# A change to a kernel

A Trainium2 kernel in raw Bass. Each change is traced through the code before it is run; then its result is given, and at the end why.

## The inputs

From the reference program:

~~~python
kernel_name = 'mk_early_fusion_d1_tok_img768_r4_8e5db4'
~~~

The reference program's inputs, by name, type and shape:

~~~text
x: float32 [2, 3, 64, 64]
txt: float32 [2, 32, 192]
L0_tok_W0: float32 [64, 48]
L0_tok_b0: float32 [64]
L0_tok_W1: float32 [64, 192]
L0_tok_b1: float32 [64]
L0_tok_W2: float32 [64, 768]
L0_tok_b2: float32 [64]
L0_tok_Wf: float32 [192, 192]
L0_tok_bf: float32 [192]
L0_tok_idx0: int32 [4096]
L0_tok_idx1: int32 [1024]
L0_tok_idx2: int32 [256]
L0_attn_qkv_w: float32 [192, 576]
L0_attn_qkv_b: float32 [576]
L0_attn_proj_w: float32 [192, 192]
L0_attn_proj_b: float32 [192]
L0_attn_fc1_w: float32 [192, 768]
L0_attn_fc1_b: float32 [768]
L0_attn_fc2_w: float32 [768, 192]
L0_attn_fc2_b: float32 [192]
L0_attn_ln1_w: float32 [192]
L0_attn_ln1_b: float32 [192]
L0_attn_ln2_w: float32 [192]
L0_attn_ln2_b: float32 [192]
L0_ffn_gate_w: float32 [32, 192]
L0_ffn_W1: float32 [32, 192, 512]
L0_ffn_b1: float32 [32, 512]
L0_ffn_W2: float32 [32, 512, 512]
L0_ffn_b2: float32 [32, 512]
L0_ffn_W3: float32 [32, 512, 64]
L0_ffn_b3: float32 [32, 64]
L0_ffn_Wl: float32 [32, 64, 192]
L0_ffn_bl: float32 [32, 192]
~~~

## The kernel

This version passes the check below. Parts that the changes do not touch are left out, as marked.

~~~python
from contextlib import ExitStack
import concourse.bass as bass
from concourse import mybir
ALU = mybir.AluOpType
ACT = mybir.ActivationFunctionType
AX_X = mybir.AxisListType.X
F32 = mybir.dt.float32
BF16 = mybir.dt.bfloat16
I32 = mybir.dt.int32
U32 = mybir.dt.uint32
NBATCH, CH, IMG = 2, 3, 64
TXT = 32
EMB = 64
D = 192
# ... lines 15 to 18 left out
E = 32
EHID, BOT = 512, 64
LEVELS = ((1, 5, 6), (2, 3, 24), (4, 1, 96))
TC = 96
NC = NBATCH * NTOK // TC
CPB = NTOK // TC
NT = NBATCH * NTOK
DH = D // 2
# ... lines 27 to 33 stand in the diff
SHARES = ((0, 2), (2, 3), (3, 5), (5, 6))
KV_BANK, Q_BANK, KVS_BANK = (4, 5, 6, 6, 0, 5), (7, 0, 2, 3), (1, 7)
ATTEND_BANK, TURN_BANK = (4, 5, 4, 4, 5, 4), (1, 7, 1, 6, 7, 6)
MAXB = (2 * NT + E * (GROUP - 1)) // GROUP // LANES + 1
NSB = MAXB + 1
SHARED = 11584
FIRST, EARLY = 6, 10
# ... lines 41 to 46 left out
B3_AT, B1_AT, BL_AT, BIASES = EHID, EHID + BOT, 2 * EHID + BOT, 2 * EHID + BOT + D
NUMBER, ACTIVE, SPENT, SPENT_2 = range(4)
X2_SP = 4
LOADED = EARLY + -(-(E - EARLY) // LOADS) * LOADS
# ... lines 51 to 67 left out
def fusion_kernel(nc, a, out):
    rows = nc.dram_tensor("expert_rows", [(MAXB + 3) * SLOTS, D], F32, kind="Internal").ap()
    answers = nc.dram_tensor("expert_answers", [2 * NT + SLOTS, D], F32, kind="Internal").ap()
    dv = dram_views(a)
    out_chunks = out.rearrange("b (c p) d -> (b c) p d", p=TC)
    with ExitStack() as ctx:
        def sb(name, shape, dt=F32):
            return ctx.enter_context(nc.sbuf_tensor(name, shape, dt))
        def sem(name):
            return ctx.enter_context(nc.semaphore(name))
        arena = sb("arena", [128, ARENA])
# ... lines 79 to 98 left out
        routing = until_w2
        until_w3 = carver(ring_end + EXPERT_N * LANES, room)
        bank = [ctx.enter_context(nc.psum_tensor(f"bank{i}", [128, 512], F32)) for i in range(8)]
        ident = sb("ident", [128, 128]); ident_bf = before_tables("ident_bf", [128, 64]).bitcast(BF16)
        iota_slot = before_tables("iota_slot", [128, E])
        iota_lo = iota_slot[:, 0:32]
        neg_part = sb("neg_part", [128, 1])
        all_ones = before_tables("all_ones", [TC, TC // 2]).bitcast(BF16); earlier = before_tables("earlier", [TC, TC // 2]).bitcast(BF16)
        minus_half = sb("minus_half", [128, NC])
        hat1 = early("hat1", [128, NBATCH, NIMG]); hat2 = before_blocks("hat2", [32, NBATCH, NIMG])
        w0T = before_blocks("w0T", [48, EMB]); w1T = before_blocks("w1T", [96, 2, EMB]); wfT = before_blocks("wfT", [EMB, 3, D])
        y1T = before_blocks("y1T", [EMB, 128]); y2T = before_blocks("y2T", [EMB, 32])
        g1 = before_blocks("g1", [128, D]); w0g2 = before_blocks("w0g2", [EMB + 32, D])
        bf_bc = before_blocks("bf_bc", [TC, D]); heads = before_blocks("heads", [DH, DH])
        hat_t = early("hat_t", [128, NBATCH, NIMG])
        off1 = sb("off1", [128, NBATCH]); off2 = sb("off2", [32, NBATCH])
# ... lines 115 to 122 left out
        w0 = early("w0", [EMB, 48]); w1 = early("w1", [EMB, 192]); w2 = early("w2", [EMB, 768])
        wf = early("wf", [DH, 2, D]); gate = early("gate", [E, D])
        eb = before_blocks("eb", [3 * E, BIASES])
        w2T = early("w2T", [96, 8, EMB]); gateT = before_tables("gateT", [DH, 2, E])
        tb = sb("tb", [EMB, 3])
        f0T = early("f0T", [48, 512]); f12T = early("f12T", [96, 4, 128])
        y0T = early("y0T", [EMB + 32, 512])
        h3 = sb("h3", [TC, NC, D]); xT = late("xT", [DH + 1, 2, NT]); x2t = late("x2t", [TC, NC, D])
        h1T = before_blocks("h1T", [128, 6, NT])
        h = before_blocks("h", [TC, NC, D]); an_room = sb("an_room", [128, NC * D]); norm_room = sb("norm_room", [128, NC * D])
        an = an_room[0:TC, :].rearrange("p (c d) -> p c d", c=NC); norm = norm_room[0:TC, :].rearrange("p (c d) -> p c d", c=NC)
        stats = sb("stats", [TC, NC, 6]); mv = sb("mv", [TC, NC, 2])
        var_e = sb("var_e", [TC, NC]); r1 = sb("r1", [TC, NC]); r2 = sb("r2", [TC, NC]); r12 = sb("r12", [TC, NC])
        rt = sb("rt", [TC, NC])
# ... lines 137 to 139 left out
        kvx = attn("kvx", [DH, 4, DH + HPH]); ksum = sb("ksum", [DH, 4])
        ot = attn("ot", [TC, 2, D]); rz = attn("rz", [TC, NC, 2, HPH])
        qkv_proj = before_blocks("qkv_proj", [DH + 1, 8 * D])
        qkv_w = qkv_proj[:, 0:6 * D].rearrange("p (k n) -> p k n", k=2); proj_w = qkv_proj[:, 6 * D:].rearrange("p (k n) -> p k n", k=2)
        eb_rest = qkv_proj[0:3 * E, 0:BIASES]
# ... lines 145 to 151 stand in the diff
        place = routing("place", [TC, NC, E]); placed = routing("placed", [TC, 2, NC, E])
        dest_f = sb("dest_f", [TC, NC, 2]); dest = sb("dest", [TC, NC, 2], I32)
        blk_i = routing("blk_i", [TC, E]).bitcast(I32); active = routing("active", [TC, E])
        upto = routing("upto", [TC, 2, E]); before = routing("before", [TC, E]); due = routing("due", [TC, 2, E])
        part = sb("part", [128, 1]); part_row = sb("part_row", [128, 1]); facts = routing("facts", [TC, 4, E]); fact = sb("fact", [TC, 4], BF16)
        first_loads = before_tables("first_loads", [TC, E]); one_block = before_tables("one_block", [TC, E]); past = routing("past", [TC, E]); owner = routing("owner", [TC, 3, E]); owner_T = sb("owner_T", [3 * E, TC], BF16)
        lap = routing("lap", [1, 3, TC]); lap_2 = an_room[0:1, EHID:EHID + 3 * TC].rearrange("o (m n) -> o m n", m=3)
        slot_row = until_w3("slot_row", [TC, 2 * SLOTS]); hot_slot = until_w3("hot_slot", [TC, NC, 2 * SLOTS])
        number_of = sb("number_of", [1, TC], I32); slot_of = sb("slot_of", [1, 2, TC + LANES], I32); load_of = sb("load_of", [1, LOADED, 3], I32); total = sb("total", [1, 3], I32);
        ring = arena[:, 0:WBUF * EXPERT_N].rearrange("p (s n) -> p s n", n=EXPERT_N)
        ring_2 = sb("ring_2", [128, WBUF_2, EXPERT_N2])
        work = arena[:, WBUF * EXPERT_N:]
        work_w1 = work[:, 0:LANES * W2_AT].rearrange("p (j f) -> p j f", j=LANES)
        work_w2 = work[:, LANES * W2_AT:LANES * EXPERT_N].rearrange("p (j k f) -> p j k f", j=LANES, k=4)
        work_w3 = work[:, LANES * EXPERT_N:LANES * (EXPERT_N + WL_AT)].rearrange("p (j k f) -> p j k f", j=LANES, k=4)
        work_wl = work[0:BOT, LANES * (EXPERT_N + WL_AT):LANES * (EXPERT_N + EXPERT_N2)].rearrange("p (j f) -> p j f", j=LANES)
# ... lines 168 to 174 stand in the diff
        b3_of = sb("b3_of", [BOT, TC])
        base = an
        slot_no = sb("slot_no", [TC, SLOTS], BF16); group_no = sb("group_no", [TC, 2, NC], BF16); in_sb = sb("in_sb", [TC, 2, NC, NSB], BF16)
        of_token = [r[0:TC, EHID + NC * SLOTS // 2:EHID + NC * SLOTS // 2 + NC * 3 * NSB // 2].bitcast(BF16).rearrange("p (c t n) -> p c t n", c=NC, t=3)
                    for r in (an_room, norm_room)]; trash = sb("trash", [SLOTS, 1])
        lo_d = sb("lo_d", [TC, NC, 2], I32); hi_d = sb("hi_d", [TC, NC, 2], I32); lo_b = sb("lo_b", [TC, NC, 2], BF16); hi_b = sb("hi_b", [TC, NC, 2], BF16)
        at_slot = [r[0:TC, EHID:EHID + NC * SLOTS // 2].bitcast(BF16).rearrange("p (c s) -> p c s", c=NC) for r in (an_room, norm_room)]
        answer_f = sb("answer_f", [SLOTS, NSB]); answer_of = sb("answer_of", [SLOTS, NSB], I32); answer_no = sb("answer_no", [SLOTS, 1], I32)
# ... lines 183 to 199 left out
        s_lg = sem("logits_done"); s_an = sem("first_norm_ready"); s_mx = sem("logits_shifted"); s_ex = sem("exp_done"); s_sel = sem("selected")
        s_rk = sem("ranks_done"); s_sched = sem("schedule_ready"); s_bzo = sem("ones_row_set")
        s_dest = sem("row_numbers_ready"); s_fact = sem("facts_ready"); s_tab = sem("tables_spread")
        s_row = sem("slot_numbers_built"); s_hs = sem("slots_onehot_ready")
        s_sc = sem("tokens_scattered"); s_xl = sem("block_loaded"); s_xt = sem("block_turned"); s_xc = sem("block_x_ready")
# ... lines 205 to 211 left out
        s_w1c = sem("work_w1_copied"); s_w2a = sem("work_w2_first_half_by_act"); s_w2d = sem("work_w2_first_half_by_dve")
        s_w2b = sem("work_w2_second_half_by_dve"); s_w2e = sem("work_w2_second_half_by_act"); s_w3c = sem("work_w3_copied"); s_wlc = sem("work_wl_copied")
        s_ld = [sem("even_expert_loaded"), sem("odd_expert_loaded")]
        s_nos = sem("slot_and_group_numbers_built"); s_at = sem("answers_placed"); s_ans = sem("answer_numbers_summed"); s_ansc = sem("answer_numbers_ready"); s_ano = sem("answer_numbers_set")
# ... lines 216 to 220 left out
        def slots(which, at, n, of=0):
            _, found = nc.values_load_multi_w_load_instructions(
                slot_of[0:1, of, bass.ds(at, n)], [which], min_val=0, max_val=(WBUF, WBUF_2)[of] - 1,
                skip_runtime_bounds_check_because="a load's number modulo the length of the ring, worked out by ring_slot")
            return found
        def weights_number(eng, at):
            return eng.value_load(number_of[0:1, bass.ds(at + LANES - 1, 1)], min_val=1, max_val=E)
        def await_weights(eng, number):
            eng.wait_ge(s_kl, number)
            eng.nop(nofuse=True)
        def blocks(eng):
            return eng.value_load(total[0:1, 0:1], min_val=2 * NT // SLOTS, max_val=MAXB)
        def blocks_but(eng, n):
            return eng.value_load(total[0:1, n:n + 1], min_val=2 * NT // SLOTS - n, max_val=MAXB - n)
        def chained(eng, s):
            count = [0]
            def link(ins):
                count[0] += 1
                ins.then_inc(s, 1)
                eng.wait_ge(s, count[0])
# ... lines 241 to 245 left out
        def load_expert(sp, e, s, s2, loaded, before_second):
# ... lines 247 to 257 left out
            sp.dma_start(into_2(0, 128, W3_AT, 4 * BOT), at("L0_ffn_W3").rearrange("o (p k) h -> p o (k h)", k=4)).then_inc(loaded, 16)
            sp.dma_start(into_2(0, BOT, WL_AT, D), at("L0_ffn_Wl").rearrange("o p h -> p o h")).then_inc(loaded, 16)
# ... lines 260 to 262 left out
        def _(sp):
# ... lines 264 to 275 left out
            sp.dma_start(rows.rearrange("(k p) d -> p k d", p=SLOTS),
                         zero[:, :].unsqueeze(1).to_broadcast([SLOTS, MAXB + 3, D])).then_inc(s_zd, 16)
            sp.wait_ge(s_tw, 16 * 9)
            sp.wait_ge(s_aw, 16 * 6)
            sp.wait_ge(s_mw, 16 * 6)
            def tell_loaded(k):
                sp.wait_ge(s_ld[k % 2], (k // 2 + 1) * 16 * LOAD_DMAS)
# ... lines 283 to 290 stand in the diff
                    sp.wait_ge(s_pr, NC)
                load_expert(sp, k, k, k, s_ld[k % 2], lambda: None)
                if k and k != FIRST:
                    tell_loaded(k - 1)
            tell_loaded(EARLY - 1)
            sp.wait_ge(s_zd, 16)
            sp.wait_ge(s_sched, 1)
            found = next_loads(EARLY)
            for k in range(EARLY, E):
                expert, spent, spent_2 = found[(k - EARLY) % LOADS]
                sp.wait_ge(s_w2b, spent)
                sp.nop(nofuse=True)
                sp.wait_ge(s_w2e, spent)
                sp.nop(nofuse=True)
                def wl_copied():
# ... lines 306 to 315 stand in the diff
            sp.nop(nofuse=True)
            for c in range(0, NC, 2):
                load_answers(sp, c)
            for c in range(NC):
                sp.wait_ge(s_fin, c + 1)
                sp.dma_start(out_chunks[c], an[:, c, :]).then_inc(s_out, 16)
            sp.wait_ge(s_out, 16 * NC)
        @block.gpsimd
        def _(pool):
# ... lines 325 to 339 left out
            pool.iota(slot_no[:, :], [[1, SLOTS]], base=0, channel_multiplier=0,
# ... lines 341 to 370 left out
            pool.dma_start(bf_bc[:, :], row(a["L0_tok_bf"]).to_broadcast([TC, D])).then_inc(s_tw, 16)
# ... lines 372 to 382 left out
            pool.dma_start(fc2_bc[:, :], row(a["L0_attn_fc2_b"]).to_broadcast([TC, D])).then_inc(s_mw, 16)
            def rstd(to, variance, first, end):
                return pool.tensor_tensor(to[:, first:end], variance[:, first:end], minus_half[0:TC, first:end], ALU.pow)
# ... lines 386 to 399 left out
            for c in range(NC):
                link(pool.tensor_tensor(base[:, c, :], h[:, c, :], x2t[:, c, :], ALU.add))
                pool.tensor_tensor(base[:, c, :], base[:, c, :], fc2_bc[:, :], ALU.add).then_inc(s_base, 1)
# ... lines 403 to 419 left out
            pool.iota(slot_row[:, :], [[1, 2 * SLOTS]], base=SLOTS, channel_multiplier=0,
                      allow_small_or_imprecise_dtypes=True).then_inc(s_row, 1)
            def scatter_tokens(chunks):
                for c in chunks:
                    for k in range(2):
                        pool.indirect_dma_start(out=rows[:, :], out_offset=bass.IndirectOffsetOnAxis(ap=dest[:, c, k:k + 1], axis=0),
                                                in_=norm[:, c, :], in_offset=None).then_inc(s_sc, 16)
            def spread_owners(b1, at):
                pool.wait_ge(s_b2, b1)
                pool.nop(nofuse=True)
                pool.tensor_copy(own[:, :, :], owner_T[:, bass.ds(at, LANES)].unsqueeze(2).to_broadcast([3 * E, LANES, GROUP])).then_inc(s_own, 1)
            def fetch_wl(b1, at):
                found = slots(mybir.EngineType.Pool, at, LANES, 1)
                await_weights(pool, weights_number(pool, at))
# ... lines 434 to 437 left out
                pool.tensor_copy(own_l[:, :, :], owner_T[:, bass.ds(at, LANES)].unsqueeze(2).to_broadcast([3 * E, LANES, GROUP]))
                for j in range(LANES):
                    ins = pool.tensor_copy(work_wl[:, j, :],
                                           ring_2[0:BOT, bass.ds(found[j], 1), WL_AT:WL_AT + D].rearrange("p o f -> p (o f)"))
# ... lines 442 to 444 left out
            def scatter_answers(b1):
# ... lines 446 to 449 left out
                pool.indirect_dma_start(out=answers[:, :], out_offset=bass.IndirectOffsetOnAxis(ap=answer_no[:, 0:1], axis=0),
                                        in_=by[:, :], in_offset=None).then_inc(s_ys, 16)
            pool.nop(nofuse=True).then_inc(s_yfree, 1)
            pool.nop(nofuse=True).then_inc(s_wlc, 1)
            pool.wait_ge(s_dest, 1)
            scatter_tokens(range(NC - 2))
            pool.wait_ge(s_sched, 1)
# ... lines 457 to 466 stand in the diff
            set_answers(1)
            scatter_answers(1)
            def free_y(stored):
                pool.wait_ge(s_ys, stored * 16)
                pool.nop(nofuse=True).then_inc(s_yfree, 1)
            most = blocks_but(pool, 1)
            with pool.Fori(1, most) as stored:
                b1 = pool.snap(stored + 1)
                at = pool.snap(b1 * LANES)
                spread_owners(pool.snap(b1 + 2), pool.snap(at + LANES))
                fetch_wl(pool.snap(b1 + 1), at)
# ... lines 478 to 480 left out
            free_y(most)
            set_answers(nb)
            scatter_answers(nb)
            pool.wait_ge(s_ys, nb * 16)
            pool.nop(nofuse=True)
        @block.vector
        def _(dve):
# ... lines 488 to 497 left out
            for l, (at, n) in enumerate(((0, 32), (32, 8), (40, 2))):
                w = 1 << LEVELS[l][1]
                last = dve.tensor_tensor(lo_mask[l][:, :, :], iota_lo[:, 0:w].unsqueeze(1).to_broadcast([128, n, w]),
                                         lo_f[:, at:at + n].unsqueeze(2).to_broadcast([128, n, w]), ALU.is_equal)
            link(last)
            dve.tensor_scalar(part[:, :], neg_part[:, :], -1.0, None, ALU.mult)
            dve.tensor_scalar(part_row[:, :], neg_part[:, :], -1.0, float(LANES), ALU.mult, ALU.add)
            dve.tensor_scalar(first_loads[:, :], iota_slot[0:TC, :], float(EARLY) - 0.5, None, ALU.is_lt)
            link(dve.tensor_scalar(one_block[:, :], iota_slot[0:TC, :], FIRST - 0.5, float(GROUP), ALU.is_gt, ALU.mult))
            dve.tensor_tensor(one_block[:, :], one_block[:, :], first_loads[:, :], ALU.mult)
            def ring_slot(to, number, wbuf, lap):
                link(dve.tensor_scalar(lap[:, 0, :], number, wbuf + 0.5, 1.0 / wbuf, ALU.is_gt, ALU.add))
                for m in range(2):
                    link(dve.scalar_tensor_tensor(out=lap[:, m + 1, :], in0=number, scalar=(m + 2) * wbuf + 0.5, in1=lap[:, m, :],
                                                  op0=ALU.is_gt, op1=ALU.add))
                link(dve.scalar_tensor_tensor(out=to, in0=lap[:, 2, :], scalar=-float(wbuf), in1=number, op0=ALU.mult, op1=ALU.add))
            dve.wait_ge(s_off, 3)
            for l, (t, n) in enumerate(((hat1, 64), (hat2, 16))):
                p = t.shape[0]
                link(dve.tensor_scalar(t[:, :, :], hat_t[0:p, :, :], n / NIMG, 0.5 * n / NIMG - 0.5, ALU.mult, ALU.add))
                dve.tensor_scalar(t[:, :, :], t[:, :, :], 0.0, float(n - 1), ALU.max, ALU.min).then_inc(s_hatp, 1)
            for i, (q, l) in enumerate(PAIRS):
# ... lines 520 to 523 left out
                link(dve.tensor_tensor(tmp, bank[6 + i % 2][:, 0:384].rearrange("p (k f w) -> p k f w", k=2, w=w),
                                       lo_mask[l][:, q0:q0 + 2, :].unsqueeze(2).to_broadcast([128, 2, f, w]), ALU.mult))
                dst = feat[l][:, :, :].rearrange("p b (k f) -> p k b f", f=f // 2)[:, q0:q0 + 2]
                src = picked[:, i % 2, :].rearrange("p (k b f w) -> p k b f w", k=2, b=2, w=w)
                dve.tensor_reduce(dst, src, AX_X, ALU.add).then_inc(s_pick, 1)
# ... lines 529 to 532 left out
            dve.tensor_scalar(y1T[:, :], bank[3][0:EMB, 0:128], tb[:, 1:2], None, ALU.add).then_inc(s_yc, 1)
            dve.tensor_scalar(y2T[:, :], bank[3][0:EMB, 128:160], tb[:, 2:3], None, ALU.add).then_inc(s_yc, 1)
            def normalise(dst, src, scale, c):
                return dve.tensor_scalar(dst[:, c, :], src[:, c, :], mv[:, c, 0:1], scale[:, c:c + 1],
                                         ALU.subtract, ALU.mult)
# ... lines 538 to 540 left out
            for c in range(NC):
                m = TC if c % CPB < CPB - 1 else TC - TXT
                dve.wait_ge(s_h, c + 1)
                dve.tensor_tensor(h[0:m, c, :], bank[6 - c % 4 // 2 * 2 + c % 2][0:m, 0:D], bf_bc[0:m, :], ALU.add).then_inc(s_hc, 1)
# ... lines 545 to 553 left out
                if c == CPB:
                    dve.wait_ge(s_r, 1)
                    for c1 in range(CPB):
                        normalise(norm, h, r12, c1).then_inc(s_n, 1)
            variance(rt, EPS, 0, NC).then_inc(s_st, 1)
            dve.wait_ge(s_r, 2)
            for c in range(CPB, NC):
                normalise(norm, h, r12, c).then_inc(s_n, 1)
            def elu_q(i):
# ... lines 563 to 565 left out
                dve.scalar_tensor_tensor(out=qT[:, m, b * NTOK:(b + 1) * NTOK], in0=bank[Q_BANK[i]][0:DH, 0:NTOK], scalar=0.0,
                                         in1=qe[:, i % 2, :], op0=ALU.max, op1=ALU.add).then_inc(s_qc, 1)
            def elu_k(c):
                dve.wait_ge(s_ke, c + 1)
                link(dve.tensor_scalar(ke[:, c % 2, :], ke[:, c % 2, :], 1.0, None, ALU.min))
                dve.scalar_tensor_tensor(out=kt[:, c, :], in0=bank[KV_BANK[c]][0:TC, 0:D], scalar=0.0,
                                         in1=ke[:, c % 2, :], op0=ALU.max, op1=ALU.add).then_inc(s_kc, 1)
            def mask_kv(b):
# ... lines 574 to 576 left out
                dve.tensor_tensor(kvx[:, g, 0:DH], kvp[:, :, 0:DH], heads[:, :].unsqueeze(1).to_broadcast([DH, 2, DH]), ALU.mult).then_inc(s_kvc, 1)
                link(dve.tensor_copy(ksum[:, g], kvp[:, :, DH]))
                one_column = heads[:, :].rearrange("p (h d) -> p h d", d=HEAD)[:, :, 0]
                dve.tensor_tensor(kvx[:, g, DH:DH + HPH], one_column.unsqueeze(1).to_broadcast([DH, 2, HPH]),
                                  ksum[:, g].unsqueeze(2).to_broadcast([DH, 2, HPH]), ALU.mult).then_inc(s_kvc, 1)
# ... lines 582 to 593 left out
            def add_attention(c):
                dve.wait_ge(s_pr, c + 1)
                dve.tensor_tensor(x2t[:, c, :], bank[2 + c % 2][0:TC, 0:D], an[:, c, :], ALU.add).then_inc(s_x2r, 1)
# ... lines 597 to 604 left out
            def normalise_x2(c):
                dve.wait_ge(s_r, NBATCH + 2 + [c < end for _, end in SHARES].index(True))
                normalise(norm, x2t, r2, c).then_inc(s_n, 1)
            elu_k(0)
            dve.wait_ge(s_r, NBATCH + 1)
            for c in range(NC):
                normalise(an, h, r1, c).then_inc(s_an, 1)
# ... lines 612 to 641 left out
            def normalise_h3(c):
                dve.wait_ge(s_r, NBATCH + 1 + len(SHARES) + c + 1)
                normalise(norm, h3, r1, c).then_inc(s_n, 1)
            for c in range(NC):
                dve.wait_ge(s_base, c + 1)
                dve.wait_ge(s_f2, c + 1)
                dve.tensor_tensor(h3[:, c, :], bank[2 + c % 2][0:TC, 0:D], base[:, c, :], ALU.add).then_inc(s_h3, 1)
# ... lines 649 to 667 left out
            def select(c0, c1):
                for k in range(2):
                    last = dve.tensor_tensor(oneh[:, k, c0:c1, :], iota_slot[0:TC, 0:E].unsqueeze(1).to_broadcast([TC, c1 - c0, E]),
                                             topi[:, c0:c1, k:k + 1].to_broadcast([TC, c1 - c0, E]), ALU.is_equal)
                link(last)
                return dve.tensor_tensor(sel[:, c0:c1, :], oneh[:, 0, c0:c1, :], oneh[:, 1, c0:c1, :], ALU.add)
# ... lines 674 to 683 left out
            best = top[:, :, 0:1]
            dve.tensor_tensor(sc[:, :, E:], top[:, :, 0:2], best.to_broadcast([TC, NC, 2]), ALU.subtract)
            for c0, c1 in ((0, CPB), (CPB, NC - 1), (NC - 1, NC)):
                last = dve.tensor_tensor(sc[:, c0:c1, 0:E], bank[SCORE_BANK[c0]][0:TC, c0 * E:c1 * E].rearrange("p (c e) -> p c e", e=E),
                                         best[:, c0:c1, :].to_broadcast([TC, c1 - c0, E]), ALU.subtract)
# ... lines 689 to 691 left out
            rank = bank[5][0:TC, 0:NC * E].rearrange("p (c e) -> p c e", c=NC)
            dve.scalar_tensor_tensor(out=blk_i[:, :], in0=counts, scalar=float(GROUP - 1), in1=one_block[:, :], op0=ALU.add, op1=ALU.max)
            link(dve.scalar_tensor_tensor(out=active[:, :], in0=counts, scalar=0.0, in1=first_loads[:, :], op0=ALU.is_gt, op1=ALU.max))
            link(dve.tensor_scalar(blk_i[:, :], blk_i[:, :], GROUP.bit_length() - 1, None, ALU.logical_shift_right))
            dve.tensor_tensor_scan(upto[:, 1, :], active[:, :], active[:, :], 0.0, ALU.add, ALU.max)
            link(dve.tensor_tensor_scan(upto[:, 0, :], blk_i[:, :], blk_i[:, :], 0.0, ALU.add, ALU.max))
            for r, length in enumerate((WBUF, WBUF_2)):
                dve.scalar_tensor_tensor(out=due[:, r, :], in0=upto[:, 1, :], scalar=float(length), in1=active[:, :], op0=ALU.add, op1=ALU.subtract)
            link(dve.scalar_tensor_tensor(out=before[:, :], in0=upto[:, 0, :], scalar=float(LANES), in1=blk_i[:, :], op0=ALU.add, op1=ALU.subtract))
            dve.tensor_scalar(facts[:, ACTIVE, :], upto[:, 1, :], part[0:TC, 0:1], None, ALU.is_le)
            for t, limit, place_of, count in ((NUMBER, before[:, :], part_row, active), (SPENT, due[:, 0, :], part, blk_i), (SPENT_2, due[:, 1, :], part, blk_i)):
                last = dve.scalar_tensor_tensor(out=facts[:, t, :], in0=limit, scalar=place_of[0:TC, 0:1], in1=count[:, :],
                                                op0=ALU.is_le, op1=ALU.mult)
            link(last)
            with nc.allow_low_precision(reason="whole numbers below 256 are exact in bf16"):
                dve.tensor_reduce(fact[:, :], facts[:, :, :], AX_X, ALU.add).then_inc(s_fact, 1)
            link(dve.tensor_scalar(past[:, :], upto[:, 0, :], part[0:TC, 0:1], None, ALU.is_gt))
            dve.scalar_tensor_tensor(out=owner[:, :, :], in0=before[:, :].unsqueeze(1).to_broadcast([TC, 3, E]), scalar=part_row[0:TC, 0:1],
                                     in1=past[:, :].unsqueeze(1).to_broadcast([TC, 3, E]), op0=ALU.is_le, op1=ALU.mult).then_inc(s_own_m, 1)
            link(dve.scalar_tensor_tensor(out=place[:, :, :], in0=before[:, :].unsqueeze(1).to_broadcast([TC, NC, E]), scalar=float(GROUP),
                                          in1=rank, op0=ALU.mult, op1=ALU.add))
            link(dve.tensor_tensor(placed[:, :, :, :], place[:, :, :].unsqueeze(1).to_broadcast([TC, 2, NC, E]),
                                   oneh[:, :, :, :], ALU.mult))
            link(dve.tensor_reduce(dest_f[:, :, :].rearrange("p c k -> p k c"), placed[:, :, :, :], AX_X, ALU.add))
            dve.tensor_copy(dest[:, :, :], dest_f[:, :, :]).then_inc(s_dest, 1)
            link(dve.tensor_scalar(total[0:1, 0:1], upto[0:1, 0, E - 1:E], float(LANES - 1), None, ALU.add))
            dve.memset(slot_of[0:1, :, TC:], 0)
            link(dve.tensor_scalar(total[0:1, 0:1], total[0:1, 0:1], LANES.bit_length() - 1, None, ALU.logical_shift_right))
            dve.tensor_scalar(total[0:1, 1:2], total[0:1, 0:1], -1.0, None, ALU.add)
            dve.tensor_scalar(total[0:1, 2:3], total[0:1, 0:1], -2.0, None, ALU.add)
            dve.wait_ge(s_tab, 1)
            dve.tensor_scalar(load_of[0:1, :, 0], bank[6][0:1, ACTIVE * TC:ACTIVE * TC + LOADED], float(E - 1), None, ALU.min)
            for t in (SPENT, SPENT_2):
                last = dve.tensor_scalar(load_of[0:1, :, t - 1], bank[6][0:1, t * TC:t * TC + LOADED], float(2 * LANES - 1), None, ALU.add)
            link(last)
            dve.tensor_scalar(load_of[0:1, :, 1:3], load_of[0:1, :, 1:3], LANES.bit_length() - 1, None, ALU.logical_shift_right)
# ... lines 728 to 731 left out
            dve.tensor_copy(own[:, :, :], bank[7][0:3 * E, 0:LANES].unsqueeze(2).to_broadcast([3 * E, LANES, GROUP])).then_inc(s_own, 1)
            dve.tensor_copy(owner_T[:, :], bank[7][0:3 * E, 0:TC]).then_inc(s_own_c, 1)
            dve.wait_ge(s_row, 1)
            def find_slots(i):
                at = slice(i * SLOTS, (i + 1) * SLOTS)
                for c in range(NC):
                    last = dve.tensor_scalar(hot_slot[:, c, at], slot_row[:, at], dest_f[:, c, 0:1], None, ALU.is_equal)
                link(last)
                for c in range(NC):
# ... lines 741 to 754 stand in the diff
                                    src[:, g * 2 * SLOTS:(g + 1) * 2 * SLOTS].rearrange("p (k s) -> p k s", k=2)).then_inc(done[g], 1)
            def copy_h1(b1):
                dve.wait_ge(s_t1, b1)
                dve.nop(nofuse=True)
                copy_turned(bh1T, bank[2], s_h1T)
            def copy_h2(b1):
                dve.wait_ge(s_t2, b1)
                dve.nop(nofuse=True)
                copy_turned(bh2T, bank[3], s_h2T)
# ... lines 764 to 766 left out
            def fetch_w2(found, b1, g, done):
                if b1 is not None:
                    dve.wait_ge((s_w2h, s_w2)[g], b1)
                    dve.nop(nofuse=True)
                for j in range(LANES - 1):
                    ins = copy_w2(found, g, j)
                ins.then_inc(done, 1)
            def fetch_w3(found):
                for j in range(LANES):
                    ins = dve.tensor_copy(work_w3[:, j, :, :].rearrange("p k f -> p (k f)"),
                                          ring_2[:, bass.ds(found[j], 1), W3_AT:W3_AT + 4 * BOT].rearrange("p o f -> p (o f)"))
                ins.then_inc(s_w3c, 1)
            def copy_z(b1):
                dve.wait_ge(s_w3, b1 + 1)
                dve.nop(nofuse=True)
                dve.tensor_copy(bz[:, :], bank[5][:, 0:BOT]).then_inc(s_z, 1)
            def copy_zT(b1, at):
                dve.wait_ge(s_tz, b1)
                dve.nop(nofuse=True)
                dve.tensor_tensor(bzT[0:BOT, :].rearrange("p (j s) -> p j s", j=LANES),
                                  bank[7][0:BOT, 0:SLOTS].rearrange("p (j s) -> p j s", j=LANES),
# ... lines 788 to 807 stand in the diff
            link(dve.tensor_copy(hi_b[:, :, :], hi_d[:, :, :]))
            dve.wait_ge(s_nos, 3)
            for k in range(2):
# ... lines 811 to 826 stand in the diff
            link(dve.scalar_tensor_tensor(out=answer_f[:, :], in0=summed[:, 1, :], scalar=float(TC), in1=answer_f[:, :], op0=ALU.mult, op1=ALU.add))
# ... lines 828 to 834 stand in the diff
                found = slots(mybir.EngineType.DVE, at + LANES, LANES)
                found_2 = slots(mybir.EngineType.DVE, at, LANES, 1)
                number = weights_number(dve, at + LANES)
                copy_h2(b1)
                copy_h1(after)
                copy_z(b1)
                fetch_w3(found_2)
                copy_zT(b1, dve.snap(b * LANES))
                await_weights(dve, number)
                fetch_w2(found, after, 0, s_w2d)
                fetch_w2(found, after, 1, s_w2b)
            found_2 = slots(mybir.EngineType.DVE, dve.snap(most * LANES), LANES, 1)
            copy_h2(most)
            copy_h1(nb)
            copy_z(most)
            fetch_w3(found_2)
            copy_zT(most, dve.snap(most * LANES - LANES))
            copy_h2(nb)
            copy_z(nb)
            copy_zT(nb, dve.snap(most * LANES))
            for c in range(NC):
                dve.wait_ge(s_pk[c], 16)
                link(dve.scalar_tensor_tensor(out=norm[:, c, :], in0=picked_y[c][:, 0, :], scalar=tw[:, c, 0:1],
                                              in1=h3[:, c, :], op0=ALU.mult, op1=ALU.add))
                dve.scalar_tensor_tensor(out=an[:, c, :], in0=picked_y[c][:, 1, :], scalar=tw[:, c, 1:2],
                                         in1=norm[:, c, :], op0=ALU.mult, op1=ALU.add).then_inc(s_fin, 1)
        @block.scalar
        def _(act):
# ... lines 863 to 891 left out
            act.activation(y0T[EMB:EMB + 32, :], hat2[:, :, :].rearrange("p b t -> p (b t)"), ACT.Relu, scale=-1.0,
# ... lines 893 to 898 left out
            act.copy(wfT[:, 2, :], bank[1][0:EMB, 192:384]).then_inc(s_wTc, 1)
            act.wait_ge(s_wT, 3)
            act.copy(w0g2[0:EMB, :], bank[2][0:EMB, 0:D]).then_inc(s_wTc, 1)
            act.copy(wfT[:, 1, :], bank[2][0:EMB, D:2 * D]).then_inc(s_wTc, 1)
# ... lines 903 to 908 left out
            act.activation(y0T[0:EMB, :], bank[2][0:EMB, :], ACT.Identity, bias=tb[:, 0:1]).then_inc(s_yc, 1)
# ... lines 910 to 912 left out
            act.copy(w0g2[EMB:EMB + 32, :], bank[5][0:32, 0:D]).then_inc(s_gc, 1)
# ... lines 914 to 968 left out
            act.activation(sc[:, :, :], sc[:, :, :], ACT.Exp).then_inc(s_ex, 1)
            act.wait_ge(s_ex, 1)
            link(act.activation(gelu_of_one[:, :], ident[0:1, 0:1], ACT.Gelu))
            act.wait_ge(s_sched, 1)
            def load_block(b1):
                act.dma_start(bx[:, :], rows[bass.ds(b1 * SLOTS, SLOTS), :]).then_inc(s_xl, 16)
            def copy_x(b1, x_at):
                act.wait_ge(s_xt, b1)
# ... lines 977 to 980 left out
                ins.then_inc(s_xc, 1)
# ... lines 982 to 1009 left out
            def copy_y(b1):
# ... lines 1011 to 1014 left out
                act.copy(by[:, :], bank[6][0:SLOTS, 0:D]).then_inc(s_by, 1)
# ... lines 1016 to 1018 left out
            await_weights(act, weights_number(act, 0))
# ... lines 1020 to 1027 left out
            await_weights(act, weights_number(act, LANES))
# ... lines 1029 to 1032 left out
            act.wait_ge(s_sc, 16 * 2 * NC)
            act.dma_start(bx[:, :], rows[3 * SLOTS:4 * SLOTS, :]).then_inc(s_xl, 16)
            copy_w2_last(found, 1)
            def fetch_w1(b1, at, y_of):
                found = slots(mybir.EngineType.Activation, at - 1, LANES + 1)
                number = weights_number(act, at)
# ... lines 1039 to 1042 left out
                await_weights(act, number)
# ... lines 1044 to 1049 left out
            nb, most, last_but_two = blocks(act), blocks_but(act, 1), blocks_but(act, 2)
# ... lines 1051 to 1054 left out
            await_weights(act, weights_number(act, 2 * LANES))
# ... lines 1056 to 1071 left out
            act.wait_ge(s_ys, nb * 16)
# ... lines 1073 to 1075 left out
            act.wait_ge(s_xl, most * 16)
            act.nop(nofuse=True)
        @block.tensor
        def _(pe):
# ... lines 1080 to 1152 left out
            pe.matmul(bank[2][0:EMB, :], w0T[:, :], f0T[:, :], start=True, stop=True).then_inc(s_y, 1)
# ... lines 1154 to 1325 left out
            pe.wait_ge(s_fact, 1)
            for t in range(4):
                ins = pe.matmul(bank[6][0:1, t * TC:(t + 1) * TC], fact[:, t:t + 1], ident_bf[0:TC, 0:TC], start=True, stop=True)
            ins.then_inc(s_tab, 1)
            pe.wait_ge(s_own_m, 1)
# ... lines 1331 to 1344 stand in the diff
                for k in range(2):
                    ins = pe.transpose(bank[4][0:(128, EMB)[k], k * SLOTS:(k + 1) * SLOTS], rows_of(bx[:, :], k), ident[:, :])
                ins.then_inc(s_xt, 1)
            def lane(j):
                return slice(j * GROUP, (j + 1) * GROUP)
            def w1_block(b1):
# ... lines 1351 to 1355 left out
                pe.wait_ge(s_xc, b1)
# ... lines 1357 to 1363 left out
            def turn_hidden(b1, hidden, ready, to, done):
                for k in range(4):
# ... lines 1366 to 1368 left out
                    ins = pe.transpose(to[:, k * SLOTS:(k + 1) * SLOTS], hidden[:, k, :], ident[:, :])
                ins.then_inc(done, 1)
            def w2_half(b1, g):
                pe.wait_ge(s_h1T[g], b1)
                pe.nop(nofuse=True)
                if g == 0:
                    pe.wait_ge(s_w2a, b1)
                    pe.nop(nofuse=True)
                    pe.wait_ge(s_w2d, b1)
                    pe.nop(nofuse=True)
                else:
                    pe.wait_ge(s_w2b, b1 + 1)
# ... lines 1381 to 1391 left out
            def w3_block(b1):
                pe.wait_ge(s_w3c, b1 + 1)
                pe.nop(nofuse=True)
                for k in range(4):
# ... lines 1396 to 1398 left out
                    for j in range(LANES):
                        ins = pe.matmul(bank[5][lane(j), 0:BOT], bh2T[:, k, lane(j)], work_w3[:, j, k, :], start=(k == 0), stop=(k == 3))
                ins.then_inc(s_w3, 1)
            def turn_z(b1):
                pe.wait_ge(s_z, b1)
                pe.nop(nofuse=True)
                pe.transpose(bank[7][0:BOT, 0:SLOTS], bz[:, :], ident[:, :]).then_inc(s_tz, 1)
            def wl_block(b1):
# ... lines 1407 to 1413 left out
                for j in range(LANES):
                    ins = pe.matmul(bank[6][lane(j), 0:D], bzT[:, lane(j)], work_wl[:, j, :], start=False, stop=True)
                ins.then_inc(s_wl, 1)
            pe.nop(nofuse=True).then_inc(s_wl, 1)
            pe.nop(nofuse=True).then_inc(s_w3, 1)
            pe.nop(nofuse=True).then_inc(s_b2, 1)
            pe.wait_ge(s_eb, 1)
# ... lines 1421 to 1442 stand in the diff
                turn_block(b1)
                turn_hidden(after, bh1, s_h1, bank[2], s_t1)
                w3_block(b1)
                add_b2(after)
                w2_half(after, 0)
# ... lines 1448 to 1454 stand in the diff
            turn_z(nb)
            wl_block(nb)
_INS = (["x", "txt"] + [f"L0_tok_{n}" for n in ("W0", "b0", "W1", "b1", "W2", "b2", "Wf", "bf", "idx0", "idx1", "idx2")]
        + [f"L0_attn_{n}" for n in ("qkv_w", "qkv_b", "proj_w", "proj_b", "fc1_w", "fc1_b", "fc2_w", "fc2_b",
                                    "ln1_w", "ln1_b", "ln2_w", "ln2_b")]
        + [f"L0_ffn_{n}" for n in ("gate_w", "W1", "b1", "W2", "b2", "W3", "b3", "Wl", "bl")])
# ... lines 1461 to 1475 left out
~~~

## The check

Each version is built for the chip and then run in the instruction-level simulator with its race detector on. The run must end, and the outputs must be finite and agree with the reference within bounds. A version can fail by a data race, a semaphore race, a deadlock, NaN or inf, wrong values, a read of memory that it has not written, or a refusal by the build. The simulator fills memory that was never written with NaN and refuses most reads of bytes that still belong to an earlier tile.

## Change 1, to the kernel above

~~~diff
--- before.py
+++ after.py
@@ -27,7 +27,7 @@
 HPH = D // 2 // 16
 SLOTS = 128
 GROUP = 32
-LOAD_DMAS, LOADS = 5, 4
+LOAD_DMAS, LOADS = 5, 2
 LANES = SLOTS // GROUP
 EPS, EPS_ATTN = 1e-5, 1e-8
 SCORE_BANK = (7, 7, 7, 6, 6, 4)
@@ -145,7 +145,7 @@
         fc1_w = before_blocks("fc1_w", [DH, 2, HID]); fc2_w = before_blocks("fc2_w", [128, 6, D])
         fc1_b = sb("fc1_b", [128, 6]); fc2_bc = before_blocks("fc2_bc", [TC, D])
         lnw = sb("lnw", [DH, 4, 2])
-        sc = routing("sc", [TC, NC, E + 2]); sm = sb("sm", [TC, NC]); top = routing("top", [TC, NC, 8])
+        by_room = sb("by_room", [SLOTS, NC * (E + 2)]); by = by_room[:, 0:D]; sc = by_room[0:TC, :].rearrange("p (c e) -> p c e", c=NC); sm = sb("sm", [TC, NC]); top = routing("top", [TC, NC, 8])
         topi = routing("topi", [TC, NC, 8]).bitcast(U32); tw = sb("tw", [TC, NC, 2])
         tws = sb("tws", [TC, NC]); oneh = routing("oneh", [TC, NC * E]).bitcast(BF16).rearrange("p (k c e) -> p k c e", k=2, c=NC)
         sel = routing("sel", [TC, (NC + 1) * E // 2]).bitcast(BF16).rearrange("p (c e) -> p c e", c=NC + 1)
@@ -168,7 +168,7 @@
         gelu_of_one = sb("gelu_of_one", [1, 1])
         zero = early("zero", [SLOTS, D])
         bx = sb("bx", [SLOTS, D]); bxT = sb("bxT", [128, 3, SLOTS]); bz = sb("bz", [SLOTS, BOT])
-        bzT = sb("bzT", [BOT, SLOTS]); by = sb("by", [SLOTS, D])
+        bzT = sb("bzT", [BOT, SLOTS])
         bh1 = sb("bh1", [SLOTS, 4, 128]); bh2 = norm_room[:, 0:EHID].rearrange("s (k p) -> s k p", k=4)
         bh1T, bh2T = (an_room[:, i * EHID:(i + 1) * EHID].rearrange("p (k s) -> p k s", k=4) for i in range(2))
         eb_bf = sb("eb_bf", [3 * E, BIASES], BF16); own = sb("own", [3 * E, LANES, GROUP], BF16); own_l = sb("own_l", [3 * E, LANES, GROUP], BF16)
@@ -283,8 +283,10 @@
                 sp.nop(nofuse=True).then_inc(s_kl, 1)
             def next_loads(k):
                 _, found = nc.values_load_multi_w_load_instructions(
-                    load_of[0:1, k:k + LOADS, :].rearrange("p o t -> p (o t)"), [mybir.EngineType.SP], min_val=0, max_val=E - 1)
-                return [found[3 * i:3 * i + 3] for i in range(LOADS)]
+                    load_of[0:1, k:k + LOADS, :].rearrange("p o t -> p (o t)"), [mybir.EngineType.SP])
+                return [(nc.s_assert_within(found[3 * i], 0, E - 1, skip_runtime_bounds_check_because="an expert's number, worked out as a rank among all experts"),
+                         nc.s_assert_within(found[3 * i + 1], 0, E - 1),
+                         nc.s_assert_within(found[3 * i + 2], 0, E - 1)) for i in range(LOADS)]
             for k in range(EARLY):
                 if k == FIRST:
                     tell_loaded(k - 1)
@@ -306,10 +308,10 @@
                     sp.wait_ge(s_wlc, spent_2)
                     sp.nop(nofuse=True)
                 load_expert(sp, expert, k % WBUF, k % WBUF_2, s_ld[k % 2], wl_copied)
+                if k > EARLY:
+                    tell_loaded(k - 1)
                 if (k - EARLY) % LOADS == LOADS - 1 and k + 1 < E:
                     found = next_loads(k + 1)
-                if k > EARLY:
-                    tell_loaded(k - 1)
             tell_loaded(E - 1)
             stored = sp.value_load(total[0:1, 0:1], min_val=2 * NT // SLOTS, max_val=MAXB)
             sp.wait_ge(s_ys, stored * 16)
@@ -457,10 +459,10 @@
             pool.wait_ge(s_own_c, 1)
             scatter_tokens(range(NC - 2, NC))
             nb = blocks(pool)
+            spread_owners(2, LANES)
             pool.wait_ge(s_xt, 2)
             pool.wait_ge(s_slot2, 1)
             fetch_wl(1, 0)
-            spread_owners(2, LANES)
             spread_owners(3, 2 * LANES)
             fetch_wl(2, LANES)
             pool.wait_ge(s_ansc, 1)
@@ -741,14 +743,6 @@
                     dve.scalar_tensor_tensor(out=hot_slot[:, c, at], in0=slot_row[:, at], scalar=dest_f[:, c, 1:2], in1=hot_slot[:, c, at],
                                              op0=ALU.is_equal, op1=ALU.add).then_inc(s_hs, 1)
             find_slots(0)
-            dve.wait_ge(s_ex, 1)
-            link(dve.tensor_reduce(sm[:, :], sc[:, :, 0:E], AX_X, ALU.add))
-            link(dve.reciprocal(sm[:, :], sm[:, :]))
-            link(dve.tensor_tensor(tw[:, :, :], sc[:, :, E:], sm[:, :].unsqueeze(2).to_broadcast([TC, NC, 2]), ALU.mult))
-            link(dve.tensor_tensor(tws[:, :], tw[:, :, 0], tw[:, :, 1], ALU.add))
-            link(dve.tensor_scalar(tws[:, :], tws[:, :], 1e-20, None, ALU.add))
-            link(dve.reciprocal(tws[:, :], tws[:, :]))
-            dve.tensor_tensor(tw[:, :, :], tw[:, :, :], tws[:, :].unsqueeze(2).to_broadcast([TC, NC, 2]), ALU.mult)
             def copy_turned(dst, src, done):
                 for g in range(2):
                     dve.tensor_copy(dst[:, 2 * g:2 * g + 2, :],
@@ -788,20 +782,30 @@
                                   b3_of[:, bass.ds(at, LANES)].unsqueeze(2).to_broadcast([BOT, LANES, GROUP]), ALU.add).then_inc(s_zT, 1)
             dve.nop(nofuse=True).then_inc(s_w3c, 1)
             dve.nop(nofuse=True).then_inc(s_w2b, 1)
-            nb, most = blocks(dve), blocks_but(dve, 1)
             found = slots(mybir.EngineType.DVE, 0, 2 * LANES)
             await_weights(dve, weights_number(dve, 0))
             fetch_w2(found, None, 0, s_w2d)
             fetch_w2(found, None, 1, s_w2b)
-            find_slots(1)
             dve.wait_ge(s_b3, 1)
             dve.tensor_copy(b3_of[:, :], bank[5][0:BOT, 0:TC])
-            copy_h1(1)
             ring_slot(slot_of[0:1, 1, 0:TC], bank[6][0:1, NUMBER * TC:(NUMBER + 1) * TC], WBUF_2, lap_2)
             dve.nop(nofuse=True).then_inc(s_slot2, 1)
+            copy_h1(1)
+            find_slots(1)
+            nb, most = blocks(dve), blocks_but(dve, 1)
+            await_weights(dve, weights_number(dve, LANES))
+            dve.wait_ge(s_ex, 1)
+            link(dve.tensor_reduce(sm[:, :], sc[:, :, 0:E], AX_X, ALU.add))
+            link(dve.reciprocal(sm[:, :], sm[:, :]))
+            link(dve.tensor_tensor(tw[:, :, :], sc[:, :, E:], sm[:, :].unsqueeze(2).to_broadcast([TC, NC, 2]), ALU.mult))
+            link(dve.tensor_tensor(tws[:, :], tw[:, :, 0], tw[:, :, 1], ALU.add))
+            link(dve.tensor_scalar(tws[:, :], tws[:, :], 1e-20, None, ALU.add))
+            link(dve.reciprocal(tws[:, :], tws[:, :]))
+            dve.tensor_tensor(tw[:, :, :], tw[:, :, :], tws[:, :].unsqueeze(2).to_broadcast([TC, NC, 2]), ALU.mult)
+            fetch_w2(found[LANES:], 1, 0, s_w2d)
+            fetch_w2(found[LANES:], 1, 1, s_w2b)
             dve.wait_ge(s_xt, 2)
             fetch_w3(slots(mybir.EngineType.DVE, 0, LANES, 1))
-            number = weights_number(dve, LANES)
             dve.tensor_scalar(lo_d[:, :, :], dest[:, :, :], SLOTS - 1, None, ALU.bitwise_and)
             link(dve.tensor_scalar(hi_d[:, :, :], dest[:, :, :], SLOTS.bit_length() - 1, None, ALU.logical_shift_right))
             dve.tensor_copy(lo_b[:, :, :], lo_d[:, :, :])
@@ -811,16 +815,25 @@
                 last = dve.tensor_tensor(in_sb[:, k, :, :], slot_no[:, 0:NSB].unsqueeze(1).to_broadcast([TC, NC, NSB]),
                                          hi_b[:, :, k:k + 1].to_broadcast([TC, NC, NSB]), ALU.is_equal)
             link(last)
-            dve.wait_ge(s_sc, 16 * 2 * NC)
-            for k in range(2):
+            def find_answers(k):
                 dve.tensor_scalar(of_token[k][:, :, 0, :], in_sb[:, k, :, :], part[0:TC, 0:1], None, ALU.mult)
                 dve.tensor_tensor(of_token[k][:, :, 1, :], in_sb[:, k, :, :], group_no[:, k, :].unsqueeze(2).to_broadcast([TC, NC, NSB]), ALU.mult)
                 dve.tensor_copy(of_token[k][:, :, 2, :], in_sb[:, k, :, :])
                 dve.tensor_tensor(at_slot[k], slot_no[:, :].unsqueeze(1).to_broadcast([TC, NC, SLOTS]),
                                   lo_b[:, :, k:k + 1].to_broadcast([TC, NC, SLOTS]), ALU.is_equal).then_inc(s_at, 1)
-            await_weights(dve, number)
-            fetch_w2(found[LANES:], 1, 0, s_w2d)
-            fetch_w2(found[LANES:], 1, 1, s_w2b)
+            found = slots(mybir.EngineType.DVE, 2 * LANES, LANES)
+            found_2 = slots(mybir.EngineType.DVE, LANES, LANES, 1)
+            dve.wait_ge(s_sc, 16 * 2 * NC)
+            find_answers(1)
+            copy_h2(1)
+            copy_h1(2)
+            find_answers(0)
+            copy_z(1)
+            fetch_w3(found_2)
+            copy_zT(1, 0)
+            await_weights(dve, weights_number(dve, 2 * LANES))
+            fetch_w2(found, 2, 0, s_w2d)
+            fetch_w2(found, 2, 1, s_w2b)
             dve.wait_ge(s_ans, 1)
             summed = bank[7][:, 0:3 * NSB].rearrange("s (t n) -> s t n", t=3)
             link(dve.tensor_copy(answer_f[:, :], summed[:, 0, :]))
@@ -828,7 +841,7 @@
             link(dve.scalar_tensor_tensor(out=answer_f[:, :], in0=summed[:, 2, :], scalar=trash[:, 0:1], in1=answer_f[:, :], op0=ALU.mult, op1=ALU.subtract))
             link(dve.tensor_scalar(answer_f[:, :], answer_f[:, :], trash[:, 0:1], None, ALU.subtract))
             dve.tensor_scalar(answer_of[:, :], answer_f[:, :], -1.0, None, ALU.mult).then_inc(s_ansc, 1)
-            with dve.Fori(0, nb - 2) as b:
+            with dve.Fori(1, nb - 2) as b:
                 b1 = dve.snap(b + 1)
                 after = dve.snap(b + 2)
                 at = dve.snap(b1 * LANES)
@@ -1331,14 +1344,13 @@
             pe.transpose(bank[7][0:3 * E, 0:TC], owner[:, :, :].rearrange("p r e -> p (r e)"), ident[0:TC, 0:TC]).then_inc(s_own_T, 1)
             def rows_of(x, k):
                 return x[:, k * 128:min(D, (k + 1) * 128)]
-            def gather_block(i, to):
-                for k in range(2):
-                    for c in range(NC):
-                        if k == 0:
-                            pe.wait_ge(s_hs, i * NC + c + 1)
-                        ins = pe.matmul(to[0:(128, EMB)[k], k * SLOTS:(k + 1) * SLOTS], rows_of(norm[:, c, :], k),
-                                        hot_slot[:, c, i * SLOTS:(i + 1) * SLOTS], start=(c == 0), stop=(c == NC - 1))
-                ins.then_inc(s_xt, 1)
+            def gather_columns(i, k, to):
+                for c in range(NC):
+                    if k == 0:
+                        pe.wait_ge(s_hs, i * NC + c + 1)
+                    ins = pe.matmul(to[0:(128, EMB)[k], k * SLOTS:(k + 1) * SLOTS], rows_of(norm[:, c, :], k),
+                                    hot_slot[:, c, i * SLOTS:(i + 1) * SLOTS], start=(c == 0), stop=(c == NC - 1))
+                return ins
             def turn_block(loads):
                 pe.wait_ge(s_xl, loads * 16)
                 pe.nop(nofuse=True)
@@ -1421,22 +1433,24 @@
             keep_warm(12, 3)
             pe.wait_ge(s_own_c, 1)
             pe.matmul(bank[5][0:BOT, 0:TC], eb_bf[:, B3_AT:B1_AT], owner_T[:, :], start=True, stop=True).then_inc(s_b3, 1)
-            gather_block(0, bank[4])
+            gather_columns(0, 0, bank[4])
+            gather_columns(0, 1, bank[4]).then_inc(s_xt, 1)
             pe.wait_ge(s_sched, 1)
             nb = blocks(pe)
             w1_block(1)
             turn_hidden(1, bh1, s_h1, bank[2], s_t1)
-            gather_block(1, bank[7])
             add_b2(1)
             w2_half(1, 0)
             w2_half(1, 1)
-            pe.wait_ge(s_xc, 2)
-            for i in range(2 * NC):
-                k, c = i // NC, i % NC
-                pe.wait_ge(s_at, k + 1)
-                ins = pe.matmul(bank[7][:, 0:3 * NSB], at_slot[k][:, c, :], of_token[k][:, c, :, :].rearrange("p w n -> p (w n)"),
-                                start=(i == 0), stop=(i == 2 * NC - 1))
-            ins.then_inc(s_ans, 1)
+            gather_columns(1, 0, bank[7])
+            gather_columns(1, 1, bank[7]).then_inc(s_xt, 1)
+            def sum_answers():
+                for i in range(2 * NC):
+                    k, c = 1 - i // NC, i % NC
+                    pe.wait_ge(s_at, 2 - k)
+                    ins = pe.matmul(bank[7][:, 0:3 * NSB], at_slot[k][:, c, :], of_token[k][:, c, :, :].rearrange("p w n -> p (w n)"),
+                                    start=(i == 0), stop=(i == 2 * NC - 1))
+                ins.then_inc(s_ans, 1)
             def to_next_block(b1, after):
                 w1_block(after)
                 turn_hidden(b1, bh2, s_h2, bank[3], s_t2)
@@ -1448,7 +1462,9 @@
                 turn_z(b1)
                 w2_half(after, 1)
                 wl_block(b1)
-            with pe.Fori(1, nb) as b1:
+            to_next_block(1, 2)
+            sum_answers()
+            with pe.Fori(2, nb) as b1:
                 to_next_block(b1, pe.snap(b1 + 1))
             turn_hidden(nb, bh2, s_h2, bank[3], s_t2)
             w3_block(nb)
~~~

### Trace

1. Diff, hunk by hunk.
- `LOADS` goes 4 to 2; `LOADED` and `load_of` follow.
- `sc` leaves `routing` for `by_room`, which `by` now shares; the old `by` is dropped.
- `next_loads` asserts bounds per value instead of inside the load.
- SP: `tell_loaded(k - 1)` moves ahead of `next_loads(k + 1)`.
- Pool: `spread_owners(2, LANES)` moves ahead of the `s_xt` and `s_slot2` waits.
- DVE: the block computing `tw` moves from after `find_slots(0)` to after `find_slots(1)`; `ring_slot`, `copy_h1(1)` and `find_slots(1)` change order.
- DVE: the `of_token`/`at_slot` code becomes `find_answers(k)`; loop trip b = 0 is peeled, with `find_answers(1)` before `copy_h2(1)` and `find_answers(0)` before `copy_z(1)`. The loop starts at 1.
- PE: `gather_block` becomes `gather_columns`, and block 2's gather into bank 7 moves after `w2_half(1, 1)`. The answer sum becomes `sum_answers`, after a peeled `to_next_block(1, 2)`. The loop starts at 2.

2. Sizes. NC = 6, TC = 96, so NT = 576 and MAXB = (1152 + 992)//32//4 + 1 = 17; NSB = 18. `LOADED` = 10 + 22 = 32 (before: 34). `next_loads` runs at k = 10, 12, ..., 30, and 30:32 is the last slice, inside `load_of`. `found` has 6 values, indexed 0 to 5. Column 0 is clamped by `ALU.min` to E - 1. Each group of two is consumed before the next load. These indices fit.

3. SP order. At k = 11 the load is issued, `tell_loaded(10)` runs, and then the registers for 12 and 13 are read. The number of `tell_loaded` calls is unchanged and none waits on a later load. It signals no later than before.

4. Does `by` overwrite `sc` too early? `by_room` is 6 * 34 = 204 columns; `by` takes 192. The last `sc` read is `dve.tensor_tensor(tw[:, :, :], sc[:, :, E:], ...)`, inside `link`, so DVE waits for its completion. The first `by` holds block 1's output, from `wl_block(1)`, whose `bzT` comes from `copy_zT(1, 0)`, later on DVE. The waits inside `wl_block` and `copy_y` are left out, but those data dependences carry the order. `s_ex` is still awaited before the first sum over `sc`. In its new home `sc` also survives `fetch_w2`, which fills the arena.

5. Pool's early `spread_owners(2, LANES)` waits for `s_b2` at 2: one from PE's nop, one from `add_b2(1)`. Can PE reach that? `turn_hidden(1)` needs only block 1's gather and W1; `add_b2(1)` now precedes gather 1. Pool's later wait for `s_xt` 2 is met by gather 1. That gather needs `s_hs` up to 12, from `find_slots(1)`, which DVE reaches after `copy_h1(1)` and `s_t1` 1. `w2_half(1, 1)` needs `s_w2b` 2: the DVE nop plus the first fetch. The printed waits form no cycle here.

6. DVE before the peeled trip. `fetch_w2(found[LANES:], 1, 0, ...)` waits for `s_w2h` 1 and the second half for `s_w2` 1, both from block 1's W2. `fetch_w3` still waits for `s_xt` 2, when `hot_slot` has been read by PE. `lap_2` is `an_room[0:1, 512:800]`; `ring_slot` links each step, so it is finished before `bh2T` is written there.

7. Bank 7. Gather 1 fills it, and `w1_block(2)` waits `s_xc` 2 before `turn_z(1)` reuses it. `sum_answers` follows `wl_block(1)`, whose `bzT` input depends on DVE having read bank 7. `turn_z(2)` waits `s_z` 2, from a `copy_z(2)` after DVE's linked reads of `summed`. `s_at` is 1 after `find_answers(1)` and 2 after `find_answers(0)`, matching `pe.wait_ge(s_at, 2 - k)` with k = 1 first. The counts match.

8. The peeled trip against the loop at b = 0: b1 = 1, after = 2, `found` at 8, `found_2` at 4, weights number at 8, `copy_zT` at 0. All equal `2 * LANES`, `LANES`, `2 * LANES`, 0. The next trip b = 1 handles b1 = 2, matching PE's loop from 2. With nb at least 9 the ranges are not empty.

9. Which bytes do the two `find_answers` calls write? `of_token` and `at_slot` take r in `(an_room, norm_room)`: index 1 is `norm_room`, index 0 is `an_room`. `at_slot` starts at 512 and takes 6 * 128 / 2 = 384 columns: 512:896. `of_token` takes 6 * 3 * 18 / 2 = 162: 896:1058. For k = 1 that is `norm_room` 512:1058; `bh2` is `norm_room` 0:512, so it is disjoint. The older `norm` readers are covered by `s_sc` 16 * 2 * NC and by `s_xt` 2. That call is clean.

10. For k = 0: `bh1T, bh2T = (an_room[:, i * EHID:(i + 1) * EHID] ...)` gives `bh2T` = `an_room` 512:1024. `find_answers(0)` writes partitions 0:96 of 512:1058, covering every column of `bh2T`. Who still reads `bh2T`? `copy_h2(1)` has just written it through `copy_turned(bh2T, bank[3], s_h2T)`. Its reader is `pe.matmul(bank[5][lane(j), 0:BOT], bh2T[:, k, lane(j)], work_w3[...])` in `w3_block(1)`.

11. Does anything between hold DVE until that reader is done? DVE's sequence is `copy_h2(1)`, `copy_h1(2)`, `find_answers(0)`, `copy_z(1)`. `copy_h1(2)` waits `s_t1` 2, raised by `turn_hidden(after, bh1, s_h1, bank[2], s_t1)`. In `to_next_block` that line stands before `w3_block(b1)`, so its count says nothing about `w3_block(1)`. `find_answers` contains no wait. The wait that would show completion, `dve.wait_ge(s_w3, b1 + 1)` in `copy_z(1)`, comes afterwards. `s_w3` is incremented on the last W3 matmul, so DVE's write and PE's read are unordered.

12. Could the omitted lines of `w3_block` (1396 to 1398) close it? They are PE waits; they can delay the reader but cannot make DVE wait for it. Nor can PE wait for `s_at` there usefully: it would then read the overwritten bytes. The Trainium skill's architecture page says engines are independent and unsynchronised access to the same memory is a hazard. After `s_t1` reaches 2, DVE has copies to do and PE goes straight to W3, so overlap is plausible, and the products would be wrong too.

13. The later reuse: `copy_h2(2)` overwrites `at_slot[0]` only after `s_ans` 1, so the sum's own reads are protected. Only the write into live `bh2T` is exposed.

14. Weighing: the registers, the `sc`/`by` sharing, bank 7 and the semaphore counts close. `find_answers(0)` over `bh2T`, ahead of the `s_w3` wait, is unordered on every schedule. Wrong values could follow, but the race should be reported first. The forecast is a data race between DVE's writes to `an_room[0:96, 512:1058]` and `w3_block(1)`'s reads of `bh2T`.

Verdict before the run: it fails with a data race (chance of passing: 4 in 100).

### Result

The version failed with a data race.

~~~text
RaceCondition: Single-core race (core 0)
WRITE(an_room) without proper synchronization with prior op WRITE(an_room) which is DVE instruction #326, but this WRITE is only synchronized with DVE instructions through #320.
Prior Instruction I-2618 : DVE TensorCopy out=[dt.float32@an_room_set+768:[[1152, 128], [1, 256]]] in=[dt.float32@bank3_set+256:[[512, 128], [1, 256]]]  update:S[block_h2T_half_1]++1
Current Instruction I-2623 : DVE TensorScalarPtr out=[dt.bfloat16@an_room_set+1792:[[2304, 96], [54, 6], [1, 18]]] in=[dt.bfloat16@in_sb_set:[[216, 96], [1, 108]], dt.float32@part_set:[[1, 96], [1, 1]]] op0=AluOpType.mult reverse0=False op1=AluOpType.bypass reverse1=False apply_transpose=False is_tensor_scalar_addr=False is_scalar_tensor_tensor=False is_tensor_tensor_scan=False negate_second_output=False 
~~~

## Trying a fix

Steps 10 and 11 place this fault. The message shows its write-side half: I-2623, the first write of `find_answers(0)`, over I-2618, DVE #326 from `copy_h2(1)`, with DVE synchronized only through #320. The `s_w3` wait in `copy_z(1)` must come first.

~~~diff
--- before.py
+++ after.py
@@ -828,6 +828,6 @@
             copy_h2(1)
             copy_h1(2)
+            copy_z(1)
             find_answers(0)
-            copy_z(1)
             fetch_w3(found_2)
             copy_zT(1, 0)
~~~

`copy_z(1)` waits for `s_w3` at 2, set by the last matmul of `w3_block(1)`, which likely waits for both halves of `s_h2T`; both the DVE writes and the PE reads then precede `find_answers(0)`. PE asks for `s_at` only in `sum_answers`, after `wl_block(1)`, so no cycle appears. Counts and space stay as they were. A later fault in omitted ACT or Pool lines remains the main risk. Chance of passing: 85 in 100.

The patched version passed the check.

The run confirms that with `find_answers(0)` behind `copy_z(1)` the race is gone and no other shows; no chip ran it. The patch cures the fault, giving up the overlap of `find_answers(0)` with the `s_w3` wait. "must come first" is too strong: filling, summing and awaiting both tables before `copy_h2(1)`, as the kernel did, would also serve. That `w3_block(1)` waits for both `s_h2T` halves is a guess at left-out lines.

## Why change 1 failed

The rule, as the checker applies it, is that a second DVE write to the same bytes needs a wait or an explicit drain showing that the first has finished; program order on DVE does not count.

Before the change both answer tables were written and summed first, and `dve.wait_ge(s_ans, 1)` stood before the loop's first `copy_h2`.

On a chip this is harmful, because the same writes are also unordered with `w3_block(1)`'s read of `bh2T` (code; engines are unsynchronised in the Trainium skill).

The trace in hindsight. Steps 10 and 11 decided it: `find_answers(0)` falls on live `bh2T` before any wait for its reader. They missed the pair reported first, DVE's own write in `copy_h2(1)`. Step 14 is false in "a data race between DVE's writes to `an_room[0:96, 512:1058]` and `w3_block(1)`'s reads": the message names two DVE writes, which meet only in part of columns 896:1024, since I-2623 writes nine of every 27 columns there. The read hazard is real by the code but was not reported separately. Steps 4 and 5 lean on left-out lines of `copy_y`, `wl_block` and `add_b2`. The patched version keeps the `sc`/`by` sharing and the early `spread_owners`, so the check accepts both there.

To carry over. When a peeled iteration moves scratch writes past the copy that fills an overlapping buffer, check both the buffer's reader on the other engine and the same engine's own earlier write for a wait that shows completion.
